# A change to a kernel

A Trainium2 kernel in Tile. Each change is traced through the code before it is run; then its result is given, and at the end why.

## The inputs

From the reference program:

~~~python
kernel_name = 'mk_cond_resid_d1_seqx_r4_d36b50'
def setup_inputs(seed: int=0):
    np.random.seed(seed)
    _w = jnp.asarray
    def _rec_inputs():
        import jax
        import jax.numpy as jnp
        _rk = jax.random.key(seed)
        x = -0.0005207 + 1.001 * jax.random.normal(jax.random.fold_in(_rk, 1), (8, 512, 256), jnp.float32)
        _lenS = 512 - jax.random.randint(jax.random.fold_in(_rk, 7), (8,), 0, max(1, 512 // 4) + 1, jnp.int32)
        _lenS2 = 512 - jax.random.randint(jax.random.fold_in(_rk, 8), (8,), 0, max(1, 512 // 4) + 1, jnp.int32)
        fside_Bx8_0 = jax.random.uniform(jax.random.fold_in(_rk, 11), (8, 8), jnp.float32, 0.0, 0.556406)
        condB_sharedgateprob = jax.random.uniform(jax.random.fold_in(_rk, 12), (8,), jnp.float32, 0.0, 0.794948)
        return (x, fside_Bx8_0, condB_sharedgateprob)
    x, fside_Bx8_0, condB_sharedgateprob = _rec_inputs()
    def _L0_cond_setup():
        import jax, jax.numpy as jnp
        import numpy as np
        E, B, S, D, F = (8, 2, 256, 256, 1024)
        key = jax.random.key(seed)
        ks = jax.random.split(key, 9)
        sc_d = 1.0 / np.sqrt(D)
        sc_f = 1.0 / np.sqrt(F)
        hidden_states = jax.random.normal(ks[0], (B, S, D), dtype=jnp.float32)
        gating_probs = jax.nn.softmax(jax.random.normal(ks[1], (B, E), dtype=jnp.float32), axis=-1)
        shared_gate_prob = jax.nn.sigmoid(jax.random.normal(ks[2], (B, 1), dtype=jnp.float32))
        Wg = jax.random.normal(ks[3], (E, D, F), dtype=jnp.float32) * sc_d
        Wu = jax.random.normal(ks[4], (E, D, F), dtype=jnp.float32) * sc_d
        Wd = jax.random.normal(ks[5], (E, F, D), dtype=jnp.float32) * sc_f
        Sg = jax.random.normal(ks[6], (D, F), dtype=jnp.float32) * sc_d
        Su = jax.random.normal(ks[7], (D, F), dtype=jnp.float32) * sc_d
        Sd = jax.random.normal(ks[8], (F, D), dtype=jnp.float32) * sc_f
        return {'hidden_states': hidden_states, 'gating_probs': gating_probs, 'shared_gate_prob': shared_gate_prob, 'Wg': Wg, 'Wu': Wu, 'Wd': Wd, 'Sg': Sg, 'Su': Su, 'Sd': Sd}
    _L0_cond_all = _L0_cond_setup()
    _L0_cond_in = {k: v for k, v in _L0_cond_all.items() if k in ('Wg', 'Wu', 'Wd', 'Sg', 'Su', 'Sd')}
    del _L0_cond_all
    return {'x': x, 'fside_Bx8_0': fside_Bx8_0, 'condB_sharedgateprob': condB_sharedgateprob, 'L0_cond_Wg': _L0_cond_in['Wg'], 'L0_cond_Wu': _L0_cond_in['Wu'], 'L0_cond_Wd': _L0_cond_in['Wd'], 'L0_cond_Sg': _L0_cond_in['Sg'], 'L0_cond_Su': _L0_cond_in['Su'], 'L0_cond_Sd': _L0_cond_in['Sd']}
~~~

## The kernel

This version passes the check below. Parts that the changes do not touch are left out, as marked.

~~~python
from contextlib import ExitStack
import concourse.bass as bass
import concourse.tile as tile
from concourse import mybir
from concourse.bass import ts
from concourse.masks import make_identity
from concourse._compat import with_exitstack
F32 = mybir.dt.float32
AF = mybir.ActivationFunctionType
ALU = mybir.AluOpType
PSUM = bass.MemoryType.PSUM
@with_exitstack
def kernel_body(
    ctx: ExitStack,
# ... lines 15 to 25 left out
):
    nc = tc.nc
    B, S, D = x.shape
    E, _, F = Wg.shape
    P = 128
    NT = S // P
    NE = E + 1
    NI = 4
# ... lines 34 to 36 left out
    PAIRS = ((1, 0), (0, 2), (3, 0), (1, 2), (3, 1), (3, 2))
    STARRED = 3
    OCT = (5, 6, 7)
    CO = tuple(c - 0.5 for c in CI)
    THREE = (("p0", "q0", 0, 1), ("p1", "q1", 2, 3), ("p2", "q2", "p3", "q3", 4, 5))
    HOSTS = {
        5: ((1, 0), (1, 1), (2, 0)),
        6: ((2, 1), (3, 0), (3, 1)),
        7: ((4, 0), (4, 1), (8, 0)),
    }
    PASSES = (
        "0a 0b 1a 1b 2a 2b 3a 3b 4a 4b 8a 5a 5b 6a 6b 7a 7b 8b",
        "0a 0b 1a 1b 2a 5a 5b 2b 3a 6a 6b 3b 4a 7a 7b 4b 8a 8b",
    )
    ACROSS = [(i, NI + j) for j in range(NI) for i in range(NI)]
    OWN = (0, 1, 2, 3)
    const = ctx.enter_context(tc.tile_pool(name="const", bufs=1))
    wpool = ctx.enter_context(tc.tile_pool(name="w", bufs=6))
    atpool = ctx.enter_context(tc.tile_pool(name="at", bufs=2))
    upool = ctx.enter_context(tc.tile_pool(name="u", bufs=3))
    xpool = ctx.enter_context(tc.tile_pool(name="xp", bufs=4))
    vpool = ctx.enter_context(tc.tile_pool(name="v", bufs=3))
# ... lines 59 to 67 stand in the diff
    dpool = ctx.enter_context(tc.tile_pool(name="d", bufs=2))
    iopool = ctx.enter_context(tc.tile_pool(name="io", bufs=4))
    dram = ctx.enter_context(
        tc.tile_pool(name="dram", bufs=1, space=bass.MemoryType.DRAM)
    )
    ps_g = ctx.enter_context(tc.tile_pool(name="ps_g", bufs=3, space=PSUM))
    ps_o = ctx.enter_context(tc.tile_pool(name="ps_o", bufs=1, space=PSUM))
    ident = const.tile([P, P], F32, name="ident")
    make_identity(nc, ident)
    gp = nc.gpsimd
    ve = nc.vector
    def weights(e):
        return (Wg[e], Wu[e], Wd[e]) if e < E else (Sg, Su, Sd)
    coef = const.tile([P, NE, B], F32, name="coef")
    NG = B * E + B
    NB = -(-NG // 32)
    gates_in = zpool.tile([P, 4, NB * 32], F32, tag="z", name="gates_in")
    gall = const.tile([P, NB * 32], F32, name="gall")
    gt = gall[:, 0 : B * E].rearrange("p (b e) -> p b e", e=E)
    sgt = gall[:, B * E : NG]
    def load_gates():
        ve.memset(gates_in[:, 0], 0.0)
# ... lines 90 to 103 left out
    def make_coef():
        rest = const.tile([P, B], F32, name="rest")
        gp.tensor_scalar(rest, sgt, -1.0, 1.0, ALU.mult, ALU.add)
        for e in range(E):
            gp.tensor_tensor(coef[:, e, :], gt[:, :, e], rest, ALU.mult)
        gp.tensor_copy(coef[:, E, :], sgt)
# ... lines 110 to 114 left out
    held = [False, False]
# ... lines 116 to 121 left out
        return ps_o.tile([P, S], F32, tag=f"po{k}", name=name), k
# ... lines 123 to 127 left out
    def load_rows(pool, tag, b, first=False):
        rows = []
        for c in range(2):
# ... lines 131 to 136 left out
            rows.append(t)
# ... lines 138 to 142 left out
    def load_turned(to, b):
        at = x[b].rearrange("(c r t) d -> r t c d", r=32, t=NT)
        for k in (1, 0):
            for q in range(4):
                nc.sync.dma_start(
                    to[k][ts(q, 32)].rearrange("r (t c d) -> r t c d", t=NT, d=32),
                    at[:, :, :, ts(4 * k + q, 32)],
                )
    def first_products(u, rows, spare):
        xt = xhub[0, 0] = xpool.tile([P, 2, S], F32, tag="x", name="x0_0")
        banks = []
        for k in range(2):
            pt, n = new_po(f"ptx0_0_{k}")
            turned[n] = True
            banks.append(pt)
# ... lines 158 to 191 left out
                    for t in range(2):
                        nc.tensor.transpose(
                            at[:, 2 * c + t], rows[i][c][:, t, ts(k, P)], ident
                        )
            for n_, k in enumerate((1, 0)):
                pt = banks[k]
                if k == 1:
                    nc.scalar.copy(xt[:, 1], pt)
                else:
                    ve.scalar_tensor_tensor(
                        xt[:, 0], xt[:, 1], -CI[i], pt, ALU.mult, ALU.add
                    )
                if n_ == 1:
                    xhub[h, i] = xt
                yield
    pin = tc.keep_in_program_order
    in_use = [0]
    IO = 4
    def form_tile(name="form", shape=(P, 2, S)):
        in_use[0] += 1
        return iopool.tile(list(shape), F32, tag="io", name=name)
# ... lines 213 to 219 stand in the diff
    def prepare_hubs(h):
        for i in range(NI):
            to = xdram[h, i] = dram.tile([P, 2, S], F32, tag=f"xd{h}_{i}", name=f"xd{h}_{i}")
            rows = [
                zpool.tile([P, S], F32, tag="z", name=f"xin{i}_{k}_{h}") for k in range(2)
            ]
            load_turned(rows, NI * h + i)
            yield from wait(4)
            yield 1
            both = form_tile()
            for k in (1, 0):
                yield "v"
                pin(ve.transpose(both[:, k], rows[k]))
                if k == 0 and CI[i] != 0.0:
                    yield "v"
                    pin(ve.scalar_tensor_tensor(
                        both[:, 0], both[:, 1], -CI[i], both[:, 0], ALU.mult, ALU.add
                    ))
            yield from wait(1)
            for k in (1, 0):
                pin(nc.sync.dma_start(to[:, k], both[:, k]))
            if not OCT:
                made_hubs.append(i)
                drop()
# ... lines 244 to 246 left out
            pin(ve.scalar_tensor_tensor(
# ... lines 248 to 251 left out
            pin(nc.sync.dma_start(xodram[i], both))
            made_hubs.append(i)
            drop()
    def one_op(to, a, b, op):
        if second_pass[0]:
            yield "p"
            gp.tensor_tensor(to, a, b, op)
        else:
            yield "v"
            pin(ve.tensor_tensor(to, a, b, op))
    def differences_of(key, at, pairs):
        for p in pairs:
# ... lines 264 to 266 left out
            to = dram.tile([P, 3, S], F32, tag=name, name=name)
            t = {}
            yield 2
            for n in (i, j):
                t[n] = form_tile()
                pin(nc.sync.dma_start(t[n], at[n]))
            yield from wait(ARRIVE)
            v, B_i, B_j = t[i][:, 0], t[i][:, 1], t[j][:, 1]
            yield from one_op(v, v, t[j][:, 0], ALU.subtract)
            if d != 1.0 and second_pass[0]:
                yield "p"
                gp.tensor_scalar_mul(v, v, 1.0 / d)
            elif d != 1.0:
                yield
                pin(nc.scalar.mul(v, v, 1.0 / d))
            yield from one_op(B_j, v, B_j, ALU.add)
            yield "p"
            gp.tensor_tensor(B_i, v, B_i, ALU.add)
            yield from wait(SETTLE)
            for k, made in enumerate((v, B_j, B_i)):
                pin(nc.sync.dma_start(to[:, k], made))
            scratch[key, p] = to
            yield from wait(LEAVE)
            drop(2)
    def prepare(h, half):
        while len(made_hubs) < NI:
            yield
        yield from differences_of(h, [xdram[h, i] for i in range(NI)], range(half, len(PAIRS), 2))
# ... lines 295 to 297 left out
    def prepare_across(half):
        for n in range(NI, 2 * NI):
            while len(made_hubs) <= n - NI:
# ... lines 301 to 303 left out
            if n not in hubs_of:
                hubs_of[n] = [form_tile(), False]
                pin(nc.sync.dma_start(hubs_of[n][0], xodram[n - NI]))
                yield from wait(ARRIVE)
                hubs_of[n][1] = True
            hub = hubs_of[n][0]
            while not hubs_of[n][1]:
                yield
            for i in (half, half + 2):
                q = NI * (n - NI) + i
                to = dram.tile([P, 3, S], F32, tag=f"xsX_{q}", name=f"xsX_{q}")
                yield 1
                f = form_tile()
                if n == NI:
                    to_x = xdram[0, i] = dram.tile([P, 2, S], F32, tag=f"xd0_{i}", name=f"xd0_{i}")
                    pin(nc.sync.dma_start(to_x, xhub[0, i]))
                yield "v"
                pin(ve.tensor_sub(f[:, 0], xhub[0, i][:, 0], hub[:, 0]))
                yield
                pin(nc.scalar.mul(f[:, 0], f[:, 0], 1.0 / (CI[i] - CO[n - NI])))
                yield "v"
                pin(ve.tensor_add(f[:, 1], f[:, 0], hub[:, 1]))
                pin(nc.sync.dma_start(to[:, 0], f[:, 0]))
                yield from wait(LEAVE)
                pin(nc.sync.dma_start(to[:, 1], f[:, 1]))
                yield from wait(1)
                yield "p"
                gp.tensor_tensor(f[:, 0], f[:, 0], xhub[0, i][:, 1], ALU.add)
                yield from wait(SETTLE)
                pin(nc.sync.dma_start(to[:, 2], f[:, 0]))
                scratch["X", q] = to
                drop()
                yield
            drop(hubs_of[n].count(None))
            hubs_of[n].append(None)
    def row_across(u, n):
        yield 2
        halves = [form_tile() for _ in range(2)]
        for k in range(NI):
            pin(nc.sync.dma_start(halves[k // 2][:, k % 2], u.oct["h", n, NI + k]))
        yield from wait(ARRIVE)
        for t in halves:
            yield "p"
            gp.tensor_tensor(t[:, 0], t[:, 0], t[:, 1], ALU.add)
        yield "p"
        to = halves[0][:, 0]
        gp.tensor_tensor(to, to, halves[1][:, 0], ALU.add)
        yield from wait(SETTLE)
        pin(nc.sync.dma_start(kept_tile(u, ("rows", n), [P, S]), to))
        yield from wait(LEAVE)
        drop(2)
    def difference_across(u, p):
        i, j = PAIRS[p]
        both = {}
        yield 2
        for n in (j, i):
            both[n] = form_tile()
            pin(nc.sync.dma_start(both[n], u.oct["P", NI + n]))
        yield from wait(ARRIVE)
        for m in range(2):
            yield "p"
            gp.tensor_tensor(both[j][:, m], both[j][:, m], both[i][:, m], ALU.subtract)
        yield from wait(SETTLE)
        pin(nc.sync.dma_start(kept_tile(u, ("f", p), [P, 2, S]), both[j]))
        yield from wait(LEAVE)
        drop(2)
    def load_x(h, i):
        xhub[h, i] = xpool.tile([P, 2, S], F32, tag="x", name=f"x{h}_{i}")
        nc.sync.dma_start(xhub[h, i], xdram[h, i])
    def x_difference(u, p):
# ... lines 374 to 380 stand in the diff
                tc.keep_in_program_order(made)
            elif d != 1.0:
                nc.scalar.mul(v, v, 1.0 / d)
        else:
            nc.sync.dma_start(v, scratch[u.forms, p][:, 0])
        u.V[p] = v
    def x_scaled(u, p):
        i, j = PAIRS[p]
        if CI[i] - CI[j] != 1.0:
            nc.scalar.mul(u.V[p], u.V[p], 1.0 / (CI[i] - CI[j]))
    def x_first_sum(u, p):
        b = u.VB[p] = bpool.tile([P, 2, S], F32, tag="b", name=f"b{u.name}_{p}")
        made = (gp if p == 4 else ve).tensor_tensor(
            b[:, 0], u.V[p], xhub[u.h, PAIRS[p][1]][:, 1], ALU.add
        )
        if p not in (0, 4):
            tc.keep_in_program_order(made)
    def x_sums(u, p):
        i, j = u.pairs[p]
        v = u.V[p]
        if (u.forms, p) not in scratch:
            if p not in u.VB:
                x_first_sum(u, p)
            b = u.VB[p]
            made = (gp if p < 5 else ve).tensor_tensor(
# ... lines 406 to 412 left out
            u.store.append((scratch[u.h, p], v, b))
# ... lines 414 to 416 left out
    def store_forms(u):
        for to, v, b in u.store:
            nc.sync.dma_start(to[:, 0], v)
            nc.sync.dma_start(to[:, 1:3], b)
# ... lines 421 to 435 left out
    class Unit:
        pass
    units = []
    for h in range(NH):
        for k, place in enumerate(PASSES[h].split()):
            e, g = int(place[0]), "ab".index(place[1])
# ... lines 442 to 447 left out
            u.Ps, u.Ds, u.f, u.bank, u.h_ = {}, {}, {}, {}, {}
            u.sg, u.rows, u.cols, u.X, u.store = {}, {}, {}, {}, []
# ... lines 450 to 453 left out
            u.C, u.pairs, u.forms = CI, PAIRS, h
            if u.kind == "X":
                u.C, u.pairs, u.forms = CI + CO, ACROSS, "X"
            elif u.kind == "Z":
                u.C, u.forms = CO, "Z"
            u.ca, u.opened, u.xo, u.P_, u.a2 = {}, {}, {}, {}, None
            units.append(u)
    octets = {}
    for u in units:
        u.nxt = next((v for v in units[u.n + 1 :] if v.kind != "L"), None)
        u.guest, u.seat = None, None
        u.roomy = u.kind == "N" and u.n + 3 < len(units) and u.nxt.kind != "Z"
# ... lines 466 to 468 left out
    for e, hosts in HOSTS.items():
        for k, (items, host) in enumerate(zip(THREE, hosts)):
            u = at_unit[(NH - 1,) + host]
            u.guest, u.seat, u.items = at_unit[NH - 1, e, 0], k, items
# ... lines 473 to 475 left out
    def remember(u, what, t, part=None, shape=None):
        if u.h or u.closes and what[0] not in ("w", "f"):
# ... lines 478 to 484 left out
        pin(nc.sync.dma_start(cache[key] if part is None else cache[key][:, part], t))
    def recall(u, what, t, part=None):
        at = cache[(u.e, u.g) + what]
        nc.sync.dma_start(t, at if part is None else at[:, part])
    def kept_tile(u, what, shape):
        if what not in u.oct:
            name = f"oct{u.e}_" + "_".join(str(k) for k in what)
            u.oct[what] = dram.tile(shape, F32, tag=name, name=name)
        return u.oct[what]
    def store_half(u, what, m, t):
        nc.sync.dma_start(kept_tile(u, what, [P, 2, S])[:, m], t)
    def store_feature(u, i, j, t):
        nc.sync.dma_start(kept_tile(u, ("h", i, j), [P, S]), t)
# ... lines 498 to 514 left out
    def scaled_d(u):
        u.a2 = dpool.tile([P, NI, P], F32, tag="a2", name=f"a2{u.name}", bufs=1)
        return nc.scalar.mul(u.a2, u.raw_d[:, :, 0:P], 2.0)
    def make_at(u, i):
        a, A = u.raw[i][:, :, 0], u.raw[i][:, :, 1]
        u.at[i] = A
        if u.C[i] == 0.0 or known(u, ("w", i)):
            return
        if u.C[i] % 1.0 and i not in u.ca:
            pin(scaled_w(u, i))
        if i in u.ca:
            gp.tensor_tensor(A, u.ca[i], A, ALU.add)
        else:
            at_of(A, u.C[i], a, A)
    def at_of(t, c, a, A):
        if c == -1.0:
            gp.tensor_tensor(t, A, a, ALU.subtract)
        else:
            gp.tensor_tensor(t, a, A, ALU.add)
            if c == 2.0:
                gp.tensor_tensor(t, t, a, ALU.add)
    def w_difference(u, p):
        i, j = u.pairs[p]
# ... lines 538 to 540 left out
        else:
            gp.tensor_tensor(U, u.at[i], u.at[j], ALU.subtract)
        u.U[p] = U
    def w_scaled(u, p):
        i, j = u.pairs[p]
        d = u.C[i] - u.C[j]
        W = bpool.tile([P, 2, 2, P], F32, tag="wb", name=f"wb{u.name}_{p}")
# ... lines 548 to 557 left out
    def w_combined(u, p):
# ... lines 559 to 562 left out
        gp.tensor_tensor(W[:, 0], u.U[p], a[0], ALU.subtract)
        gp.tensor_tensor(W[:, 1], a[1], u.U[p], ALU.subtract)
# ... lines 565 to 578 left out
    def make_ad(u):
        a, A = u.raw_d[:, :, 0:P], u.raw_d[:, :, P : 2 * P]
        t = A[:, 1:NI]
        if u.nxt is None:
            t = dpool.tile([P, NI - 1, P], F32, tag="a2", name=f"ad{u.name}", bufs=1)
        if u.n == 0:
            u.a2 = dpool.tile([P, NI, P], F32, tag="a2", name=f"a2{u.name}", bufs=1)
        have = u.nxt is not None and known(u, ("wd",))
        for i in range(NI):
            u.ad[i] = A[:, i]
            if CI[i] != 0.0 and not have:
                u.ad[i] = t[:, i - 1]
                if CI[i] == 2.0 and u.a2 is not None and u.n:
                    gp.tensor_tensor(u.ad[i], u.a2[:, i], A[:, i], ALU.add)
                else:
                    at_of(u.ad[i], CI[i], a[:, i], A[:, i])
        if u.n == 0:
            nc.scalar.mul(u.a2, a, 2.0)
    def d_forms(u, p):
        i, j = PAIRS[p]
        lo, hi = min(i, j), max(i, j)
        both = u.dforms[p] = upool.tile([P, 3, P], F32, tag="ud", name=f"ud{u.name}_{p}", bufs=5)
        U, W = both[:, 0], both[:, 1:3]
        u.Ud[p] = U
        u.Wd[p] = {lo: W[:, 0], hi: W[:, 1]}
        if known(u, ("d", p)):
            recall(u, ("d", p), both)
            return
        gp.tensor_tensor(U, u.ad[i], u.ad[j], ALU.subtract)
        at, d = U.unsqueeze(1).to_broadcast([P, 2, P]), CI[i] - CI[j]
        for c, a in ((2.0, u.a2), (1.0, u.raw_d)):
            while a is not None and d >= c:
                gp.tensor_tensor(W, at, a[:, lo : hi + 1 : hi - lo, 0:P], ALU.subtract)
# ... lines 612 to 618 stand in the diff
    def new_bank(u, m, name, spare=False):
        if spare and u.n == 0:
            turned[m] = False
            return ps_o.tile([P, S], F32, tag=f"po{m}", name=f"{name}{m}_{u.name}")
        return ps_g.tile([P, S], F32, tag=f"g{m}", name=f"{name}{m}_{u.name}")
    def finish(u, m, i, j, bank):
        if m == 0:
            s = spool.tile([P, S], F32, tag="sg", name=f"sg{i}{j}_{u.name}")
            nc.scalar.activation(s, bank, AF.Silu)
            u.sg[i, j] = s
        else:
            b = j if u.kind == "X" else NI * u.h + j
            t = hpool.tile([P, S], F32, tag="h", name=f"h{i}{j}_{u.name}")
            ve.scalar_tensor_tensor(
                t, u.sg[i, j], coef[:, u.e, b : b + 1], bank, ALU.mult, ALU.mult
            )
            if u.kind != "X":
                u.h_[i, j] = t
            elif i >= NI > j:
                u.h_[i - NI, j] = t
            else:
                store_feature(u, i, j, t)
                u.h_["far", i, j] = t
    def P_step(u, i, m):
# ... lines 643 to 652 left out
        if u.kind == "A":
            if i == 3:
                t = hpool.tile([P, S], F32, tag="h", name=f"P{i}{m}_{u.name}")
# ... lines 656 to 713 left out
        u.xo[n] = iopool.tile([P, 2, S], F32, tag="io", name=f"xo{u.name}_{n}")
# ... lines 715 to 718 left out
    def seed(u, p, ms=(0, 1)):
        i, j = u.pairs[p]
# ... lines 721 to 723 left out
    def R1_step(u, p, m):
        i, j = u.pairs[p]
        bank = u.bank[j, i, m]
        nc.tensor.matmul(
            bank, u.U[p][:, m], u.V[p], start=False, stop=True, skip_group_check=True
        )
        if (u.n, p, m) != (0, 5, 1):
            open_other(u, p, m)
    def open_other(u, p, m):
        i, j = u.pairs[p]
        other = new_bank(u, m, f"c{i}{j}")
        made = ve.tensor_sub(other, u.Ds[j, m], u.bank[j, i, m])
        u.bank[i, j, m] = other
        if (u.n, p, m) == (0, 5, 1):
            tc.keep_in_program_order(made)
    def R_step(u, p, m, r):
        i, j = u.pairs[p] if r == 0 else u.pairs[p][::-1]
        bank = u.bank[i, j, m]
        nc.tensor.matmul(
            bank, u.W[p][:, r, m], u.VB[p][:, r],
            start=False, stop=True, skip_group_check=True,
        )
        if r == 1:
            ve.tensor_add(bank, bank, u.Ds[j, m])
# ... lines 748 to 757 stand in the diff
        )
    def h_sums(u, p):
        i, j = u.pairs[p]
        if u.kind == "X":
            at = j - NI, i
            u.sums += [("rows", at[0], at), ("cols", at[1], at), ("far", j, ("far", i, j))]
            return
        if not starred(u, p):
            return
        if u.kind != "Z" or p > 0:
            h_difference(u, p)
        for k, l in ((i, j), (j, i)):
            for which, n in (("rows", k), ("cols", l)):
                u.sums.append((which, n, (k, l)))
    def add_sum(u):
        while u.sums:
            which, n, at = u.sums.pop(0)
            if which == "far":
                if at[1] == 0:
                    continue
                far_sum(u, n, at[1])
                return
            sums = getattr(u, which)
            first = n not in sums
            if first and u.kind == "X" and (which, n) not in u.opened:
                u.opened[which, n] = at
                continue
            if first:
                sums[n] = sumpool.tile(
                    [P, S], F32, tag="sum", name=f"{which}{n}_{u.name}"
                )
            other = u.h_[u.opened.get((which, n), (n, n))] if first else sums[n]
            gp.tensor_tensor(sums[n], other, u.h_[at], ALU.add)
            return
    def far_sum(u, n, i):
# ... lines 793 to 804 stand in the diff
    def starred(u, p):
        return u.n + 1 < len(units) or p < STARRED
    def closes(u, p):
        return ending(u) and starred(u, p) or u.n + 2 == len(units) and p >= STARRED
    def ending(u):
        return u.closes and u.h + 1 == NH
    kept = {}
    def keep(u, acc, *keys):
        for key in keys:
            if key in acc:
                kept[key] = dram.tile(
                    [P, S], F32, tag=f"kept{key[0]}{key[1]}", name=f"kept{key[0]}{key[1]}"
                )
                nc.sync.dma_start(kept[key], acc[key])
    DOWN_ACROSS = ("p0", 0, "p1", 1, 3, "p2", 2, 4, 5, "p3", "q0", "q1", "q2", "q3")
    def guest_loads(L, items):
        for what in items:
            if isinstance(what, str):
                which, n = "rows" if what[0] == "p" else "cols", int(what[1])
                getattr(L, which)[n] = load_kept(L, (which, n), sumpool, "sum")
                if n not in L.piece:
                    t = L.piece[n] = atpool.tile([P, D], F32, tag="at", name=f"wd{n}_{L.name}")
                    nc.sync.dma_start(t, cache[L.e, L.g, "wd"][:, n])
                    L.ad[n] = t[:, P : 2 * P]
                if what[0] == "p":
                    continue
            else:
                i, j = PAIRS[what]
                L.h_[i, j] = load_kept(L, ("h", i, NI + j), hpool, "h")
                L.h_[j, i] = load_kept(L, ("h", j, NI + i), dpool, "a2", 1)
                d_forms(L, what)
            yield
    def load_kept(u, what, pool, tag, bufs=None):
        t = pool.tile([P, S], F32, tag=tag, name="_".join(map(str, what)) + u.name, bufs=bufs)
        nc.sync.dma_start(t, u.oct[what])
        return t
    def look_ahead(u, items):
        if u.kind != "X":
            return
        for k, what in enumerate(items):
            if isinstance(what, int) and k < 2 and what not in u.X:
                if k == 0 or PAIRS[what] in u.h_ and PAIRS[what][::-1] in u.h_:
                    h_difference(u, what)
    def down(u, acc):
# ... lines 849 to 888 left out
            po, k = new_po(f"{key[0]}{key[1]}_{u.name}")
            turned[k] = False
            nc.tensor.matmul(po, w, b, start=True, stop=True)
            return po, k
        late = []
        def close_late(one=False):
            while late:
                p, i, d = late.pop(0)
                V = acc["V", p]
                if abs(d) == 1.0:
                    gp.tensor_tensor(
                        acc["b", i], acc["b", i], V, ALU.add if d > 0 else ALU.subtract
                    )
                else:
                    put(("b", i), V, 1.0 / d, True)
                    if one:
                        break
        def pair(p):
            i, j = PAIRS[p]
            d = CI[i] - CI[j]
            A, k = single(("r", p), u.Wd[p][i], u.h_[i, j])
            put(("B", j), A, 1.0)
# ... lines 911 to 918 stand in the diff
            else:
                if p in OWN:
                    o, full = seeded(("S", p), *args)
                    if not full:
                        ve.tensor_add(o, o, acc["S", p])
                else:
                    o, _ = single(("s", p), *args)
                put(("B", i), o, -1.0)
                put(("V", p), o, -1.0)
            yield
            nc.tensor.matmul(
                A, u.Ud[p], u.X[p], start=False, stop=True, skip_group_check=True
            )
            put(("V", p), A, 1.0)
            if closes(u, p):
                late.extend(((p, i, d), (p, j, -d)))
            held[k] = False
            po_next[0] = 1 - k
            if opened:
                keep(u, acc, ("V", p), ("S", p))
            yield
        if u.kind == "X":
            order = DOWN_ACROSS
        elif u.kind == "L":
            order = tuple(what for items in THREE for what in items)
        elif u.kind == "A":
            order = (0, 1, 2, 3, "p0", "q0", 4, 5, "q1", "p1", "q2", "p2", "q3", "p3")
        elif u.n + 1 < len(units):
            order = (0, 1, 2, 3, 4, "p0", "q0", 5, "q1", "p1", "q2", "p2", "q3", "p3")
        else:
            order = (0, 1, 2, "q1", "q2", "p1", "q0", "p2", "p0", "q3", "p3")
        if u.kind != "L":
            remember(u, ("wd",), u.raw_d)
        done = {}
# ... lines 953 to 958 stand in the diff
            if what[0] == "p":
                close_late()
            if what[0] == "p":
                flush_sums(u, "rows", i)
                done[what] = carried(
                    ("b", i), u.piece[i][:, 0:P] if u.piece else u.raw_d[:, i, 0:P], u.rows[i]
                )
            else:
                flush_sums(u, "cols", i)
                if u.kind == "L":
                    po = carried(("B", i), u.ad[i], u.cols[i])
                else:
                    po, _ = single(("q", i), u.ad[i], u.cols[i])
                    put(("B", i), po, 1.0)
                done[what] = po
                close_late(True)
            if opened:
                keep(u, acc, ("b" if what[0] == "p" else "B", i))
            if ending(u) and f"p{i}" in done and f"q{i}" in done:
                if CI[i] != 0.0:
                    put(("B", i), acc["b", i], -CI[i])
# ... lines 980 to 982 left out
    def turn_back(h, i, r):
        b = NI * h + i
        block = ends.pop((h, i, r))
# ... lines 986 to 991 left out
    def scaled_add(to, t, s):
        if abs(s) == 1.0:
            yield "p"
            gp.tensor_tensor(to, to, t, ALU.add if s > 0 else ALU.subtract)
        else:
            yield "v"
            pin(ve.scalar_tensor_tensor(to, t, s, to, ALU.mult, ALU.add))
    def close_rows(h, rows):
        for i in rows:
            yield 2
            y = form_tile(f"y{h}_{i}")
            for r in range(2):
                pin(nc.sync.dma_start(y[:, r], kept["bB"[r], i]))
            first = True
            for p, (k, j) in enumerate(PAIRS):
# ... lines 1007 to 1013 left out
                pin(nc.sync.dma_start(vs[:, 0], kept["V", p]))
                if p in OWN:
                    pin(nc.sync.dma_start(vs[:, 1], kept["S", p]))
                yield from wait(ARRIVE)
                if p in OWN:
                    yield "p"
                    gp.tensor_tensor(vs[:, 0], vs[:, 0], vs[:, 1], ALU.subtract)
                    if i == k:
                        yield "p"
                        gp.tensor_tensor(y[:, 1], y[:, 1], vs[:, 1], ALU.subtract)
                yield from scaled_add(y[:, 0], vs[:, 0], s)
                drop()
# ... lines 1026 to 1029 left out
            to = form_tile(f"to{h}_{i}")
            for r in range(2):
                yield "v"
                pin(ve.transpose(to[:, r], y[:, r]))
            drop()
            yield 1
            xr = form_tile(f"xr{h}_{i}", (P, S // 32, 2, 32))
            for q in range(4):
                pin(nc.sync.dma_start(xr[ts(q, 32)], squares(x, NI * h + i, q)))
            yield from wait(ARRIVE)
            for r in range(2):
                yield "p"
                gp.tensor_tensor(
                    xr[:, :, r], to[:, r].rearrange("p (c d) -> p c d", d=32), xr[:, :, r], ALU.add
                )
            drop()
            yield from wait(SETTLE)
            for q in range(4):
                pin(nc.sync.dma_start(squares(out, NI * h + i, q), xr[ts(q, 32)]))
            yield from wait(LEAVE)
            drop()
# ... lines 1051 to 1056 left out
    def add_x(h, i):
        lower, upper = (ends[h, i, r] for r in range(2))
        xt = turned_x.pop(i)
        gp.tensor_tensor(lower, lower, xt[:, 0], ALU.add)
        if CI[i] == 1.0:
            gp.tensor_tensor(lower, lower, xt[:, 1], ALU.add)
        elif CI[i] != 0.0:
            ve.scalar_tensor_tensor(lower, xt[:, 1], CI[i], lower, ALU.mult, ALU.add)
        gp.tensor_tensor(upper, upper, xt[:, 1], ALU.add)
    def cross(u, i, j, r, first):
# ... lines 1067 to 1069 left out
        nc.tensor.matmul(
            cross_banks[r], u.raw_d[:, i, ts(r, P)], u.h_[i, j],
# ... lines 1072 to 1076 left out
    def square_back(h, i):
        to = xpool.tile([P, 2, S], F32, tag="x", name=f"tq{h}_{i}")
        at = out[NI * h + i].rearrange("(c r t) d -> r t c d", r=32, t=NT)
        for r in range(2):
            ve.transpose(to[:, r], ends.pop((h, i, r)))
            for q in range(4):
                (nc.scalar if i and q % 2 else nc.sync).dma_start(
                    at[:, :, :, ts(4 * r + q, 32)],
                    to[ts(q, 32), r].rearrange("r (t c d) -> r t c d", t=NT, d=32),
# ... lines 1086 to 1096 left out
    def tail(u, i, j, first):
        for t in range(NT):
            bank, opens = tail_part(j, t)
            nc.tensor.matmul(
                bank, u.h_[i, j][:, ts(t, P)], u.raw_d[:, i],
# ... lines 1102 to 1115 left out
        for what in "Q00 Q01 P10 P11 P20 P21 Q10 Q11 Q20 Q21 P30 P31 R00 Q30 R01 Q31".split()
    ]
    OPENING_STEPS = HUB_STEPS[:10] + [("P", 3, 0), ("R", 0, 0), ("P", 3, 1), ("R", 0, 1)]
    def prepare_next(u, p):
        nxt = u.nxt
        if nxt.kind == "X":
# ... lines 1122 to 1138 left out
        elif p >= 2:
            load_w(nxt, p - 2)
            if p < 5 and u.kind != "Z":
                make_at(nxt, p - 2)
            elif u.kind == "Z" and p > 2:
# ... lines 1144 to 1147 left out
    def end_next(u, p):
        nxt = u.nxt
        if nxt.kind == "X":
# ... lines 1151 to 1155 left out
    def first_step(u, m):
        nxt = u.nxt
        if nxt.kind == "X":
# ... lines 1159 to 1161 left out
        elif nxt.kind == "Z":
# ... lines 1163 to 1172 left out
    def across(u):
# ... lines 1174 to 1176 left out
        last = len(u.pairs) - 1
# ... lines 1178 to 1183 left out
        for q, (i, n) in enumerate(u.pairs):
# ... lines 1185 to 1187 left out
            if q + 3 <= last:
# ... lines 1189 to 1193 left out
            if last - 5 < q < last:
                load_x(u.h, q - last + 4)
            if q >= last - 3:
                prepare_next(u, q - last + 5)
            if q < last:
# ... lines 1199 to 1203 left out
            for m in range(2):
                if q < last:
# ... lines 1206 to 1209 left out
                for r in (1, 0):
                    if (m, r) == (0, 1) and 0 < q < last:
# ... lines 1212 to 1215 left out
                    if (m, r) == (0, 0) and q < last:
                        w_combined(u, q + 1)
                    R_step(u, q, m, r)
                    if q == last and m == 1 and r == 0:
                        last_scaled(u)
                    for _ in range(min(len(pending), 2 if (i, m, r) in TWO_AT else 1)):
                        hub_f(u, *pending.pop(0))
                    if m == 1 and r == 0:
                        h_sums(u, q)
                        if q + 2 <= last:
# ... lines 1226 to 1248 left out
    def load_diagonal(u):
        for n in range(NI):
            u.h_[n, n] = load_kept(u, ("h", NI + n, NI + n), hpool, "h")
# ... lines 1252 to 1261 left out
    def gate_up(u):
        nxt = u.nxt
# ... lines 1264 to 1278 left out
        if u.kind == "Z":
# ... lines 1280 to 1286 left out
        for kind, i, m in () if u.kind == "Z" else HUB_STEPS if u.n else OPENING_STEPS:
# ... lines 1288 to 1315 left out
        for p in range(len(PAIRS)):
            last = p + 1 == len(PAIRS)
# ... lines 1318 to 1324 left out
            if nxt is not None and nxt.kind == "X" and p == 5:
                w_combined(nxt, 0)
            if nxt is not None:
                if u.kind == "Z":
# ... lines 1329 to 1331 left out
                for k in FORMS.get(u.forms_at, FORMS[None]).get(p, ()) if u.n and u.kind != "Z" else ():
                    d_forms(u, k)
            if not last and u.n:
# ... lines 1335 to 1337 left out
            for m in range(2):
                stepped = True
                if not last:
# ... lines 1341 to 1350 left out
                for r in range(2):
# ... lines 1352 to 1354 left out
                    if u.kind == "Z" and p == 1 and (m, r) == (1, 0):
                        h_difference(u, 0)
# ... lines 1357 to 1383 left out
                    if last and m == 1 and r == 1 and nxt is not None:
                        if u.kind == "Z":
# ... lines 1386 to 1401 left out
    ORDERS = {
        "X": 'GDGGDGGDGGDGDGDGDGGDGDGGGGGGGGGGGGGGGGGGGGGGGGGDGGGGGGGGGGGGGGGGGGGGGGDGGDGGDGGGDGGGGGGGGGGGGGGGGGGGGGDGGDGGDGGGGDGGDGGDGGGGDGGGGGGGG',
        "Z": 'GGGDGGDGGDGGDGGDGGDGDGGDGGDGGDGGDGGDGGDGDGGDGGDGGDGGDGGDGD',
    }
    MORE = {"A": 2, ("A", "after X"): 5, ("N", "after X"): 3, ("N", "after"): 3, ("N", "second"): 3}
    def spread(tokens, start, total):
        out, room, k = {}, sum(t in "DE" for t in tokens), 0
        for t in tokens:
            k += t in "DE"
            at = start + (total - start) * k / room
            out.setdefault(min(total, int(at) if at == int(at) else int(at) + 1), []).append(t)
        return out
    def order_of(u, place, left):
        if u.nxt is None:
            return LAST
        if u.n == 0:
            return FIRST
        if u.kind in "XZ":
            return ORDERS[u.kind]
        more = MORE.get((u.kind, place), MORE.get(u.kind, 0))
        if not more and not u.guest and u.nxt.kind != "Z":
            return ORDER
        hub = {2 * k: ["D"] for k in range(1, 9)}
# ... lines 1425 to 1431 stand in the diff
            for k, some in enumerate(groups):
                tokens += "L" * (k + 1 == len(groups)) + "DDD" * (k > 0) + some
            tokens += "D" * (18 + more - tokens.count("D"))
        total = 50 if u.nxt.kind == "Z" else 52
        rest = spread(tokens, 16, total)
        line = ""
        for g in range(1, total + 1):
            line += "G" + "".join(hub.get(g, [])) + "".join(rest.get(g, []))
        return line
    def take_of(order, left, least):
        done, nG = 0, 0
        for k, what in enumerate(order):
            if what == "G":
                if nG >= least and done >= left:
                    break
                nG += 1
            done += what == "D"
        return nG, order[k:].count("D")
    FIRST = "TGGTGGTGG" + "G" * 16 + BLOCK * 5
    LAST = (
        HUB + BLOCK * 4 + "GDGDGDGDGDGD" + "GDGDAAZBGBGGYGYYYZBXBX" + "XXSS"
# ... lines 1453 to 1468 left out
    by_hand.enter_context(
        tc.manual_schedule(engines=HAND | {mybir.EngineType.Activation})
    )
    loaded = [load_rows(hpool, "h", 0, True)]
    load_rest(loaded[0], 0)
    load_w(units[0], 0, (nc.scalar, nc.sync))
    load_gates()
    spare = touch_banks()
    for i in range(1, NI):
        loaded.append(load_rows(hpool, "h", i))
        load_w(units[0], i)
    turning = turn_x(0, loaded)
    first_products(units[0], loaded[0], spare)
    for m in range(2):
        P_step(units[0], 0, m)
    load_d(units[0])
    make_coef()
    for i in range(NI):
        make_at(units[0], i)
    behind, acc = iter(()), {}
    aheads = [[prepare_hubs(1)], []]
    for half in range(2):
        if OCT:
            aheads[half].append(prepare_across(half))
        aheads[half].append(prepare(1, half))
    wanted, queue = [None, None], []
    ALL = tuple(range(1, 106))
# ... lines 1496 to 1501 stand in the diff
    FLUSH = 36
    def step_ahead(u, slot, key):
        taken = set()
        if u.nxt is not None and u.nxt.kind == "Z" and key > BEFORE_Z:
            return
        for k, lane in enumerate(aheads):
            what = wanted[k]
# ... lines 1509 to 1515 stand in the diff
            taken.add(what)
            while lane or queue:
                if not lane:
                    lane.append(queue.pop(0))
                try:
                    wanted[k] = next(lane[0])
                    break
                except StopIteration:
                    lane.pop(0)
                    wanted[k] = None
    prior, left = None, 0
    for u in units:
        if u.kind == "L":
            continue
        second_pass[0] = u.n > 18
        final = u.closes
        nxt = u.nxt
        if prior is None:
            place = None
        elif prior.kind in "XZ":
            place = "after X" if prior.kind == "X" else "after"
        else:
            place = {"after": "second", "second": "third"}.get(place)
# ... lines 1539 to 1545 stand in the diff
        take, own = take_of(order, left, {"X": 20, "Z": 21}.get(u.kind, TAKE))
        left = 26 - own
        chores, nC = {}, 0
        if u.kind == "Z":
            next(g)
            chores = inner_chores(u)
        elif u.guest:
            arriving = guest_loads(u.guest, u.items)
            if u.seat == 0:
                visiting = down(u.guest, acc)
        for what in order:
            if what == "G":
                if nG == take:
                    for _ in behind:
                        pass
                    if u.opens:
                        acc = {}
                    behind = down(u, acc)
                if final and nxt is not None and nG in (18, 21, 24, 27):
                    load_x(u.h + 1, (nG - 18) // 3)
                if nxt is None and nG == FLUSH:
                    for lane in aheads + [queue]:
                        for some in lane:
                            for _ in some:
                                pass
# ... lines 1571 to 1576 left out
                        both = iopool.tile([P, NT, D], F32, tag="io", name=f"xin{b}")
# ... lines 1578 to 1580 left out
                if nG > (17 if u.kind == "Z" else min(take, TAKE) if u.n else take + 6) and nG % 2 == 0 or nxt is None:
# ... lines 1582 to 1589 left out
                spent[0] += 1
# ... lines 1591 to 1596 left out
            elif what == "B":
                turn_back(u.h, *ENDS.pop(0))
            elif what == "X":
                i, j, pools = TAILS.pop(0)
# ... lines 1601 to 1603 left out
            elif what == "Y":
                cross(u, *CROSS.pop(0))
            elif what == "A":
                add_x(u.h, ADDED.pop(0))
            elif what == "Z":
                square_back(u.h, SQUARES.pop(0))
            elif what == "S":
                store_rows(STORES.pop(0))
            else:
# ... lines 1613 to 1618 left out
                if what == "L":
# ... lines 1620 to 1625 left out
        for _ in g:
            pass
        prior = u
        if u.kind == "X":
            far = next(v for v in units if v.kind == "Z" and v.e == u.e)
            queue += [row_across(far, n) for n in range(NI)]
            if u.e == OCT[0]:
                queue += [differences_of("Z", xodram, (p,)) for p in range(len(PAIRS))]
# ... lines 1634 to 1636 left out
        if u.n == 0:
            by_hand.close()
            by_hand.enter_context(tc.manual_schedule(engines=HAND))
        for _ in turning:
            pass
# ... lines 1642 to 1654 left out
def kernel(**inputs):
# ... lines 1656 to 1662 left out
    for name in _INS:
        a = _np.ascontiguousarray(inputs[name])
        arrays[f"in_{name}_dram"] = a
        args.append(nc.dram_tensor(f"in_{name}_dram", a.shape, _mybir.dt.from_np(a.dtype), kind="ExternalInput").ap())
    for i, (shape, dtype) in enumerate(_OUTS):
        dt = _mybir.dt.from_np(_np.dtype(dtype))
        args.append(nc.dram_tensor(f"out_{i}_dram", shape, dt, kind="ExternalOutput").ap())
# ... lines 1670 to 1674 left out
~~~

## The check

Each version is built for the chip and then run in the instruction-level simulator with its race detector on. The run must end, and the outputs must be finite and agree with the reference within bounds. A version can fail by a data race, a semaphore race, a deadlock, NaN or inf, wrong values, a read of memory that it has not written, or a refusal by the build. The simulator fills memory that was never written with NaN and refuses most reads of bytes that still belong to an earlier tile. Tile gives a tile its slot at its first write; tiles of one tag take their slots in the order in which the code first writes them, while other ready work may be reordered; a deadlock over slots is found when the kernel is built.

## Change 1, to the kernel above

~~~diff
--- before.py
+++ after.py
@@ -59,9 +59,9 @@
     bpool = ctx.enter_context(tc.tile_pool(name="b", bufs=2))
     ppool = ctx.enter_context(tc.tile_pool(name="p", bufs=6))
     ddpool = ctx.enter_context(tc.tile_pool(name="dd", bufs=8))
-    hpool = ctx.enter_context(tc.tile_pool(name="h", bufs=10))
+    hpool = ctx.enter_context(tc.tile_pool(name="h", bufs=9))
     sumpool = ctx.enter_context(tc.tile_pool(name="sum", bufs=8))
-    tpool = ctx.enter_context(tc.tile_pool(name="t", bufs=2))
+    tpool = ctx.enter_context(tc.tile_pool(name="t", bufs=3))
     apool = ctx.enter_context(tc.tile_pool(name="ap", bufs=1))
     zpool = ctx.enter_context(tc.tile_pool(name="z", bufs=6))
     spool = ctx.enter_context(tc.tile_pool(name="s", bufs=3))
@@ -213,7 +213,7 @@
     def drop(n=1):
         in_use[0] -= n
     second_pass = [False]
-    ARRIVE, SETTLE, LEAVE = (4, 4), (4, 6), (2, 4)
+    ARRIVE, SETTLE, LEAVE = (4, 4), (4, 8), (2, 4)
     def wait(n):
         for _ in range(n[second_pass[0]] if isinstance(n, tuple) else n):
             yield
@@ -374,7 +374,7 @@
         i, j = u.pairs[p]
         v = vpool.tile([P, S], F32, tag="v", name=f"v{u.name}_{p}")
         if (u.forms, p) not in scratch:
-            assert u.kind not in ("X", "Z")
+            assert u.n == 0
             d = CI[i] - CI[j]
             made = ve.tensor_sub(v, xhub[u.h, i][:, 0], xhub[u.h, j][:, 0])
             if p >= 2:
@@ -612,7 +612,12 @@
                 at, d = W, d - c
         u.unsaved.append((spent[0] + 12, p))
     spent = [0]
+    later = []
     def save_forms(u):
+        while later and later[0][0] <= spent[0]:
+            _, last, to, t = later.pop(0)
+            pin(nc.sync.dma_start(to, t))
+            drop(2 * last)
         while u.unsaved and u.unsaved[0][0] <= spent[0]:
             p = u.unsaved.pop(0)[1]
             remember(u, ("d", p), u.dforms[p])
@@ -748,10 +753,6 @@
         finish(u, m, i, j, bank)
     def h_difference(u, p):
         i, j = PAIRS[p]
-        if u.kind == "L":
-            u.X[p] = u.h_[i, j]
-            gp.tensor_tensor(u.X[p], u.h_[j, i], u.h_[i, j], ALU.subtract)
-            return
         u.X[p] = tpool.tile([P, S], F32, tag="t", name=f"X{p}_{u.name}")
         (gp if known(u, ("d", 0)) and u.roomy else ve).tensor_tensor(
             u.X[p], u.h_[j, i], u.h_[i, j], ALU.subtract
@@ -793,12 +794,12 @@
         if i == 1:
             if n % 2 == 0:
                 u.far = form_tile(f"far{n}_{u.name}")
+                in_use[0] += 1
             u.fars[n] = u.far[:, n % 2]
         to = u.fars[n]
         gp.tensor_tensor(to, u.h_["far", 0, n] if i == 1 else to, u.h_["far", i, n], ALU.add)
         if i == NI - 1:
-            nc.sync.dma_start(kept_tile(u, ("cols", n - NI), [P, S]), to)
-            drop(n % 2)
+            later.append((spent[0] + 8, n % 2, kept_tile(u, ("cols", n - NI), [P, S]), to))
     def flush_sums(u, which, n):
         while any(w == which and k == n for w, k, _ in u.sums):
             add_sum(u)
@@ -911,8 +912,6 @@
             held[k] = True
             close_late()
             yield
-            if u.kind == "L":
-                h_difference(u, p)
             args = u.Wd[p][j], u.h_[j, i]
             if p in OWN and not closes(u, p):
                 carried(("S", p), *args)
@@ -953,6 +952,9 @@
         for k, what in enumerate(order):
             look_ahead(u, order[k : k + 3])
             if isinstance(what, int):
+                if u.kind == "L":
+                    h_difference(u, what)
+                    yield
                 yield from pair(what)
                 continue
             i = int(what[1])
@@ -1425,7 +1427,7 @@
         tokens = "D" * (18 + more)
         if u.guest:
             pairs = sum(isinstance(what, int) for what in u.items)
-            groups = ["EE"] * ((len(u.items) - pairs) // 2) + ["EEE"] * pairs
+            groups = ["EE"] * ((len(u.items) - pairs) // 2) + ["EEEE"] * pairs
             for at, _ in zip((8, 12) if len(groups) == 3 else (8, 10, 12), groups[:-1]):
                 hub[at].append("L")
             tokens = "D" * (left - 5 if place == "after" else max(3, left - 8))
@@ -1496,6 +1498,7 @@
     SLOTS = {
         "pass 0": {"v": (21, 33, 45, 57, 70, 82, 89, 101), "p": (33, 40, 53, 65, 80, 101)},
         "A": {"v": (19, 33, 37, 65, 77, 84, 101), "p": (4, 33, 40, 48, 53, 60, 68, 80, 88)},
+        "A after X": {"v": (33, 37, 65, 77, 84, 101), "p": (33, 40, 48, 53, 60, 68, 80, 88)},
         "pass 1": {"v": (33, 37, 41, 53, 65, 77, 89, 101), "p": tuple(range(21, 95))},
     }
     BEFORE_Z = 70
@@ -1509,7 +1512,7 @@
             if key % 2 == 0 and u.n < 18 and what not in ("v", "p"):
                 continue
             if isinstance(what, int):
-                if u.nxt and u.nxt.kind == "X" and slot > 4 or in_use[0] + what > IO:
+                if u.nxt and u.nxt.kind == "X" and slot > (9 if u.slots == "A after X" else 4) or in_use[0] + what > IO:
                     continue
             elif what and (what in taken or key not in SLOTS[u.slots][what]):
                 continue
@@ -1539,7 +1542,7 @@
         u.forms_at = "late" if place in ("after", "second") else "guest" if u.guest else None
         if place == "third" and not u.guest:
             u.forms_at = "third"
-        u.slots = "A" if u.kind == "A" else "pass 0" if u.n < 19 else "pass 1"
+        u.slots = "A after X" if u.kind == "A" and place == "after X" else "A" if u.kind == "A" else "pass 0" if u.n < 19 else "pass 1"
         g = (across if u.kind == "X" else gate_up)(u)
         nG = nD = 0
         order = order_of(u, place, left)
~~~

### Trace

1. Hunks in order.
 - `hpool` (tag "h") goes from 10 to 9 slots and `tpool` (tag "t") from 2 to 3.
 - `SETTLE` for the second pass goes from 6 to 8.
 - The assert in `x_difference` becomes `u.n == 0`.
 - A list `later` is drained in `save_forms` by a pinned store and `drop(2 * last)`.
 - `h_difference` loses its in-place "L" branch.
 - `far_sum` counts one more in `in_use` and defers its store.
 - `pair` loses the L call. The loop in `down` gains that call and a `yield`.
 - A guest's pair takes "EEEE" instead of "EEE".
 - `SLOTS` gains "A after X", a slot limit becomes 9 there, and `u.slots` selects it.

2. Space. Both tags hold `[P, S]` F32 with S = 512, so 2048 bytes per partition. The change is −2048 + 2048 = 0, and SBUF use is unchanged.

3. Does the new L difference read the right data? `guest_loads` writes `L.h_[i, j]` (tag "h") and `L.h_[j, i]` (tag "a2") by DMA. Both are SBUF tiles of `[P, S]`. `h_difference` writes a fresh `X{p}` tile with `u.h_[j, i] - u.h_[i, j]`, the same value that the in-place form gave. For L, `u.roomy` is False because `u.kind == "N"` fails, so `ve` is used. VectorE may take two SBUF inputs, and all start at partition 0, so no quadrant differs. The names `L.h_`, `L.X` and `L.Wd` are made in the unit loop or in `d_forms`.
 In the old order `single(("r", p), ..., u.h_[i, j])` had to be issued before the overwrite. Now nothing is overwritten, so the early position is harmless. `pair` reads `u.X[p]` in its `u.Ud[p]` matmul, after the difference. Closed.

4. Steps per guest pair. `pair` yields three times: after `close_late()`, after the `put`s, and at its end. With the new `yield` that is four, and "EEEE" supplies four. Group 0 for seat 0 (`"p0", "q0", 0, 1`) is "EE", then 2 × "EEEE". Seat 2 has (6 − 2)//2 = 2 "EE" and 2 "EEEE", four groups against four yields of `guest_loads`. The L positions remain 8, 12 (or 8, 10, 12) plus one before the last group.
 Trip for seat 0: item 0 is loaded at 12, its EEEE runs in group 1, then "L" loads item 1, then "DDD", then EEEE. When item 1 is loaded, all reads of item 0 are already emitted, so the single "a2" slot can be released. Had "EEE" stayed, the fourth step would have fallen behind that load. The counts match.

5. Does the "t" tag deadlock? For a running unit of kind N, `h_sums` makes `X[p]` after pair p, and `down` frees it with the `Ud` matmul. Two slots carried this before, when L used none. An L pair makes one and frees it within its own EEEE, so it adds at most one live tile, and the new count adds one slot. One question remains: two more E tokens over the same G steps can move some D tokens later, so a host's own `X` could stay longer. `spread` places token k at `start + (total - start) * k / room`. With room near 30, two extra tokens move a D by at most about two or three G. `TAKE` and `ORDER` are left out, so the exact overlap cannot be formed. It stays a risk.

6. Does "h" with 9 deadlock? At the start, `load_rows(hpool, ...)` makes 2 tiles for each of 4 rows, 8 in all. One further tile of `finish` is the ninth, and `turn_x` frees the rows as it goes. In a usual unit there are four diagonals. After pair (1,0) the sums use diagonals 1 and 0, after (0,2) diagonal 2, after (3,0) diagonal 3. Around pair 2, with three pairs open, that is 6 tiles plus diagonal 3, so 7, and sums not yet taken can add some. A guest's tile adds one or two. It is now released after the `("r", p)` matmul and the difference, the second E step, where before it held `X` until the last. That shortens the guest's hold, which fits taking one slot away. The X, Z and A peaks depend on lines left out (656 to 713, 1226 to 1248). No overflow is shown.

7. Balance of `in_use`. For n even, `form_tile` adds 1 and the new line 1 more, so 2. For n odd, none are added. The entries are appended with `last` 0 and 1, so `drop(0)` and `drop(2)` follow. Balanced. The tile is one "io" slot, so counting 2 only holds the lanes back.

8. Is the deferred store safe? `to` is the half `u.far[:, n % 2]`. `far_sum` for the next n writes the other half. The slot stays until the pinned `dma_start(to, t)` reads it, since that instruction is an accessor that is traced later. `spent[0] + 8` rises monotonically, so popping the head is right. In ACROSS order, n = 5 ends at q = 7, and n = 6 first needs a new far tile at i = 1, q = 9, about two pairs later. If `spent` advances with each G, that is roughly twelve steps against a delay of 8, so the old tile is usually stored first. Even with both alive, io has 4 slots and the doubled count keeps lanes away.
 The readers of `("cols", n)` are `load_kept` in the guest's unit in the last pass, long after. `kept_tile` is evaluated at the append, so the key exists. The call places of `save_forms` are left out. Its existing work on `u.unsaved` uses the same clock.

9. New assert. It fires if `(u.forms, p)` is absent from `scratch` for any unit but the first. Unit 0 hands `scratch[u.h, p]` to `u.store` in `x_sums`, so units of pass 0 find keys. For h = 1 the keys come from `prepare(1, half)`, whose first forms need only that the lanes advance through pass 0. The extra counts in X can slow lanes, but the hubs and forms of half 1 are queued from the start. X and Z were already under an assert, and X forms are made by `prepare_across` in the same lanes before `far_sum` ever runs. Z differences are queued after the first X. "A after X" drops early keys (19; 4) but lets int requests start up to slot 9. Key times cannot be formed fully.

10. `SETTLE` 8 only lengthens waits in lanes. Stores still follow the arithmetic, with dependencies tracked. `FLUSH` exhausts the lanes at the end, so nothing stays unsent. `u.slots = "A after X"` has its key in `SLOTS`, and the comparison in `step_ahead` uses the same string.

11. Weighing. No data or value fault is found: the difference, the step counts and the `in_use` balance close. The riskiest new access is L's `X` in "t", closed by `tpool` bufs=3 and by "EEEE" matching the four yields. What remains is a slot deadlock in "h" or "t" at build, or a late lane tripping the assert. Neither is shown by the printed lines. The forecast is a pass.

Verdict before the run: it passes the check (chance of passing: 75 in 100).

### Result

The version passed the check. It also gave the right result on a Trainium2 chip.

## Why change 1 passed

A near version deadlocked:

~~~text
DeadlockException: Deadlock detected!
Tile form_10540 (needed by I-10543, InstDMACopy from kernel.py::343) is waiting for a slot of tag 'io' of pool 'io' (bufs=4); all of that tag's slots are held by far6_0_7_1_10189, form_10512, form_10513, form_10539.
Tile h_0_51_5_0_12109 (needed by I-12110, InstDMACopy from kernel.py::838) is waiting for a slot of tag 'a2' of pool 'd' (bufs=1); all of that tag's slots are held by a20_8_1_10465.
Tile xr1_0_18264 (needed by I-18265, InstDMACopy from kernel.py::1055) is waiting for a slot of tag 'x' of pool 'xp' (bufs=4); all of that tag's slots are held by x1_0_10672, x1_1_10689, x1_2_10725, x1_3_10749.
[cut]
~~~

From that version to this one (the hunks that bear on the fault; 5 others are left out):

~~~diff
--- before.py
+++ after.py
@@ -616,5 +616,7 @@
     def save_forms(u):
         while later and later[0][0] <= spent[0]:
-            pin(nc.sync.dma_start(*later.pop(0)[1:]))
+            _, last, to, t = later.pop(0)
+            pin(nc.sync.dma_start(to, t))
+            drop(2 * last)
         while u.unsaved and u.unsaved[0][0] <= spent[0]:
             p = u.unsaved.pop(0)[1]
@@ -793,10 +795,10 @@
             if n % 2 == 0:
                 u.far = form_tile(f"far{n}_{u.name}")
+                in_use[0] += 1
             u.fars[n] = u.far[:, n % 2]
         to = u.fars[n]
         gp.tensor_tensor(to, u.h_["far", 0, n] if i == 1 else to, u.h_["far", i, n], ALU.add)
         if i == NI - 1:
-            later.append((spent[0] + 10, kept_tile(u, ("cols", n - NI), [P, S]), to))
-            drop(n % 2)
+            later.append((spent[0] + 8, n % 2, kept_tile(u, ("cols", n - NI), [P, S]), to))
     def flush_sums(u, which, n):
         while any(w == which and k == n for w, k, _ in u.sums):
~~~

The easiest place to break is the "io" tag, with `IO = 4` slots. `far_sum` now only appends its store to `later`, so the far tile keeps its slot until `save_forms` emits `pin(nc.sync.dma_start(to, t))`. The code's own rule is that `step_ahead` grants a lane's request for tiles only while `in_use[0] + what` is at most `IO`, so a far tile should stay counted until the instruction that frees it has been emitted. Here `drop(2 * last)` follows the store, and `in_use[0] += 1` after `form_tile` counts each far tile as two, which holds the lanes back further.

The near version ran `drop(n % 2)` beside the append, before the store existed. Its message fits: "io" is held by far6_0_7_1_10189, form_10512, form_10513 and form_10539, while form_10540 needs a fifth slot. With far6 uncounted, two forms plus a request for two made 4 and passed the test. Likely the far store was traced behind the pinned load that needs form_10540 on the same queue, so neither could go first. The waits on "a2" and "x" are likely consequences. The other lines that differ were not run apart from these.

The trace in hindsight. The forecast was right. Steps 7 and 8 come nearest: they balance +2 against `drop(0)` and `drop(2)` and say the doubled count keeps lanes away, yet they never say why the drop must follow the store. Step 11 instead ranks L's `X` in "t" as riskiest. Step 10's "so nothing stays unsent" does not follow from its reason: the `FLUSH` loop drains `aheads + [queue]`, never `later`, which only `save_forms` empties. Step 8's "roughly twelve steps" rests on a guess about `spent`; steps 5, 6 and 9 lean on left-out lines. The pass settles the slot doubts on "h" and "t" and the assert.

To carry over. When a store that frees a pooled tile is deferred, check that the hand-kept slot count is lowered only where that store is emitted, and that tiles opened without asking the counter have slots reserved.
